# A change to a kernel

A Trainium2 kernel in raw Bass. Each change is traced through the code before it is run; then its result is given, and at the end why.

## The inputs

From the reference program:

~~~python
kernel_name = 'mk_gnn_preln_d1_gnn_r8_4a04e2'
_drawn_inputs = setup_inputs
def setup_inputs(seed: int=0):
    np.random.seed(seed)
    _w = jnp.asarray
    def _rec_inputs():
        import jax
        import jax.numpy as jnp
        _gk = jax.random.key(seed)
        x = -0.0003713 + 1 * jax.random.normal(jax.random.fold_in(_gk, 1), (12500, 128), jnp.float32)
        src = jax.random.randint(jax.random.fold_in(_gk, 2), (200000,), 0, 12500, jnp.int32)
        dst = jnp.minimum((12500 * jax.random.uniform(jax.random.fold_in(_gk, 3), (200000,)) ** 2.0).astype(jnp.int32), 99999)
        _o = jnp.argsort(dst, stable=True)
        src = src[_o]
        dst = dst[_o]
        edge_type_4 = jax.random.randint(jax.random.fold_in(_gk, 12), (200000,), 0, 4, jnp.int32)
        return (x, src, dst, edge_type_4)
    x, src, dst, edge_type_4 = _rec_inputs()
    def _L0_gnn_setup():
        import jax, jax.numpy as jnp
        import numpy as np
        N_NODES = 12500
        N_EDGES = 75000
        IN_FEATS = 128
        OUT_FEATS = 128
        N_ETYPES = 4
        key = jax.random.key(seed)
        k_x, k_ei, k_et, k_w, k_b = jax.random.split(key, 5)
        x = jax.random.normal(k_x, (N_NODES, IN_FEATS), dtype=jnp.float32)
        edge_index = jax.random.randint(k_ei, (2, N_EDGES), 0, N_NODES, dtype=jnp.int64)
        edge_types = jax.random.randint(k_et, (N_EDGES,), 0, N_ETYPES, dtype=jnp.int64)
        W = jax.random.normal(k_w, (N_ETYPES, IN_FEATS, OUT_FEATS), dtype=jnp.float32) * (1.0 / np.sqrt(IN_FEATS))
        b = jax.random.normal(k_b, (N_ETYPES, OUT_FEATS), dtype=jnp.float32) * 0.01
        return {'x': x, 'edge_index': edge_index, 'edge_types': edge_types, 'W': W, 'b': b}
    _L0_gnn_all = _L0_gnn_setup()
    _L0_gnn_in = {k: v for k, v in _L0_gnn_all.items() if k in ('W', 'b')}
    del _L0_gnn_all
    return {'x': x, 'src': src, 'dst': dst, 'edge_type_4': edge_type_4, 'L0_gnn_W': _L0_gnn_in['W'], 'L0_gnn_b': _L0_gnn_in['b']}
def setup_inputs(seed=0):
    import zlib
    import numpy as np
    out = dict(_drawn_inputs(seed))
    spreads = {}
    factors = {'L0_gnn_b': 2.754}
    for name, (base, spread) in spreads.items():
        noise = np.random.default_rng([zlib.crc32(name.encode()), seed]).standard_normal(out[name].shape)
        drawn = base * np.exp(spread * noise) if base else spread * noise
        out[name] = jnp.asarray(drawn.astype(out[name].dtype))
    for name, factor in factors.items():
        out[name] = (out[name] * factor).astype(out[name].dtype)
    return out
~~~

## The kernel

This version passes the check below. Parts that the changes do not touch are left out, as marked.

~~~python
import concourse.bass as bass
import numpy as np
from concourse import mybir
F32 = mybir.dt.float32
I32 = mybir.dt.int32
ALU = mybir.AluOpType
ACT = mybir.ActivationFunctionType
AX = mybir.AxisListType
P = 128
EPS = 1e-5
SB_TILES = 8
SLOTS = 5
BANKS = 4
LAG = 3
EARLY_SBS = 15
EARLY_ROUNDS = 2
NARROW_ROUNDS = 2
GROUP = 14
STATS_STEPS = 7
LATE_ROUNDS = 2
STORE = 4
Y_SLOTS = 7
EARLY_LEAD = 8
DIRECT = 1
def gnn_program(nc, x, src, dst, etype, w, b, out, table):
# ... lines 26 to 43 left out
    early_tiles = EARLY_SBS * SB_TILES
# ... lines 45 to 53 left out
    def sb(name, shape, dt=F32):
        return nc.alloc_sbuf_tensor(name, shape, dt)
    def ps(name, shape):
        return nc.alloc_psum_tensor(name, shape, F32)
    def sem(name):
        return nc.alloc_semaphore(name)
# ... lines 60 to 64 left out
    node_iota = sb("node_iota", [P, P])
# ... lines 66 to 92 left out
    stage = sb("stage", [P, Y_SLOTS * ydim + 4 * P])
# ... lines 94 to 99 left out
    flat_early = early_x[:, :, :].rearrange("p t f -> p (t f)")
    freed = NARROW_ROUNDS * SB_TILES
    e_stats = sb("e_stats", [P, SB_TILES, 6])
# ... lines 103 to 107 left out
    e_h = stage[:, 0:SB_TILES * d].rearrange("p (t f) -> p t f", f=d)
# ... lines 109 to 113 left out
    early_onehot = stage[:, key_end:key_end + SB_TILES * P].rearrange("p (t n) -> p t n", n=P)
    assert key_end + SB_TILES * P <= Y_SLOTS * ydim + 4 * P
    type_mask = sb("type_mask", [P, SB_TILES, P])
# ... lines 117 to 119 left out
    own_messages = sb("messages", [P, SLOTS - 1, SB_TILES, d])
    own_onehot = sb("onehot", [P, SB_TILES, P])
    shared = [lists[:, k * SB_TILES:(k + 1) * SB_TILES, :].bitcast(F32) for k in range(SLOTS)]
    messages = [own_messages[:, k, :, :] for k in range(SLOTS - 1)] + [shared[SLOTS - 1]]
    onehots = [own_onehot[:, :, :]] + shared[0:SLOTS - 1]
    ps_y = ps("ps_y", [P, 2, 512])
    ps_sum = ps("ps_sum", [P, BANKS, 512])
    ps_t = ps_sum[:, BANKS - 2:BANKS, :]
    ps_i = ps("ps_i", [P, 4, P])
    ps_node = ps("ps_node", [P, P])
# ... lines 130 to 142 left out
    own_steps = sem("own_steps")
# ... lines 144 to 163 left out
    last_window_added = sem("last_window_added")
# ... lines 165 to 173 left out
    y_done = sem("y_done")
    y_ready = sem("y_ready")
    y_stored = [sem(f"y_stored{k}") for k in range(Y_SLOTS)]
    slot_free = [sem(f"slot_free{k}") for k in range(SLOTS)]
    gathered = [sem(f"gathered{k}") for k in range(SLOTS)]
    early_gathered = sem("early_gathered")
    e_stats_taken = sem("e_stats_taken")
    e_mean_var_ready = sem("e_mean_var_ready")
    e_std_ready = sem("e_std_ready")
    e_rstd_ready = sem("e_rstd_ready")
    e_norm_ready = sem("e_norm_ready")
    e_h_ready = sem("e_h_ready")
    e_mask_ready = sem("e_mask_ready")
    e_used = sem("e_used")
    key_onehot_ready = sem("key_onehot_ready")
    key_onehot_free = sem("key_onehot_free")
    h_sums_ready = sem("h_sums_ready")
    onehot_ready = [sem(f"onehot_ready{half}") for half in range(2)]
    first_half_done = sem("first_half_done")
    pair_done = sem("pair_done")
    pair_added = sem("pair_added")
    stored = sem("stored")
    flat_ranges = ranges[:, :, :].rearrange("p c s -> p (c s)")
    flat_rows = table_row[:, :, :].rearrange("p c t -> p (c t)")
    flat_dst = dst_col[:, :, :].rearrange("p c t -> p (c t)")
    flat_acc = acc[:, :, :].rearrange("p n f -> p (n f)")
    flat_shift = shift[:, :, :].rearrange("p g n -> p (g n)")
    flat_rstd = rstd[:, :, :].rearrange("p g n -> p (g n)")
    w_flat = w_sb[:, :, :].rearrange("i t o -> i (t o)")
    table_rows = table.rearrange("n (t f) -> (n t) f", f=d)
    chunk_edges = P * P
    max_pairs = full_sbs * node_tiles + node_tiles
    def halves(tiles):
        return (0, -(-tiles // 2)), (-(-tiles // 2), tiles)
    def wait(eng, signal, value):
        if not isinstance(value, int) or value > 0:
            eng.wait_ge(signal, value)
    def load_windows(eng, s):
        reg = eng.alloc_register(f"{eng.engine.name}_windows_{nc.next_id()}")
        eng.reg_load([reg], flat_ranges[0:1, bass.ds(s * 4 + 3, 1)])
        return eng.snap(reg, min_val=1, max_val=node_tiles), [reg]
    def counter(eng, name, start=0):
        reg = eng.alloc_register(f"{eng.engine.name}_{name}")
        eng.reg_mov(reg, start)
        return reg, lambda: eng.snap(reg, min_val=start, max_val=max_pairs + start)
    def groups_of(eng, group):
        group(0, False)
        with eng.Fori(1, groups - 1) as g:
            group(g, False)
        group(groups - 1, True)
    with nc.Block() as block:
        @block.sync
        def _(sp):
            lists = ((src_rows, src), (type_rows, etype), (dst_rows, dst))
            def load_chunks(rows, dram, a, z, signal):
                sp.dma_start(rows[:, a:z, :], dram[a * chunk_edges:z * chunk_edges].rearrange("(c r e) -> r c e", r=P, e=P)
                             ).then_inc(signal, 16)
# ... lines 231 to 235 left out
            for rows, dram in lists:
                load_chunks(rows, dram, 2, full_chunks, loaded_edges)
                at = full_chunks * chunk_edges
                sp.dma_start(rows[0:tail_rows, full_chunks, :],
                             dram[at:at + tail_rows * P].rearrange("(r e) -> r e", e=P)).then_inc(loaded_edges, 16)
                at += tail_rows * P
                sp.dma_start(rows[tail_rows:tail_rows + 1, full_chunks, 0:edge_tail],
                             dram[at:at + edge_tail].rearrange("(r e) -> r e", r=1)).then_inc(loaded_edges, 16)
            def sp_group(g, tiles):
                if tiles:
                    wait(sp, loaded_x_rest, g * 16)
                    at = (g + 2) * GROUP
                    sp.dma_start(flat_acc[:, bass.ds(at * d, tiles * d)].rearrange("p (n f) -> p n f", f=d),
                                 x[bass.ds(at * P, tiles * P), :].rearrange("(n p) f -> p n f", p=P)).then_inc(loaded_x_rest, 16)
                for i in range(GROUP):
                    n = g * GROUP + i
                    sp.wait_ge(y_ready, n + 3)
                    sp.dma_start(table[bass.ds(n * P, P), :], y[:, i % Y_SLOTS, :]).then_inc(y_stored[i % Y_SLOTS], 16)
# ... lines 254 to 267 left out
        def _(pool):
# ... lines 269 to 281 left out
            for t in range(DIRECT):
                pool.indirect_dma_start(early_x[:, t, :], None, x,
                                        bass.IndirectOffsetOnAxis(ap=src_direct[:, t:t + 1], axis=0)).then_inc(early_gathered, 16)
            pool.wait_ge(early_cols, 1)
            for t in range(DIRECT, early_tiles):
# ... lines 287 to 289 left out
                pool.indirect_dma_start(early_x[:, t, :], None, x,
                                        bass.IndirectOffsetOnAxis(ap=src_col[:, t:t + 1], axis=0)).then_inc(early_gathered, 16)
            for k in range(Y_SLOTS):
                pool.wait_ge(y_stored[k], 16 * node_tiles // Y_SLOTS)
            pool.wait_ge(index_cols, groups + 1)
            pool.wait_ge(lohi_ready, 2 * groups)
            def gather(i, k, tiles=SB_TILES):
                wait(pool, slot_free[k], i)
                at = (EARLY_SBS + i * SLOTS + k) * SB_TILES
                for t in range(tiles):
                    rows = edge_tail if at + t == full_edge_tiles else P
                    pool.indirect_dma_start(
                        messages[k][0:rows, t, :], None, table_rows,
                        bass.IndirectOffsetOnAxis(ap=flat_rows[0:rows, at + t:at + t + 1], axis=0)).then_inc(gathered[k], 16)
            for i in range(rounds):
                for k in range(SLOTS):
# ... lines 306 to 308 left out
        def _(act):
            def load_x(a, z, signal):
                act.dma_start(acc[:, a:z, :], x[a * P:z * P, :].rearrange("(n p) f -> p n f", p=P)).then_inc(signal, 16)
            act.dma_start(src_direct[:, :], src[0:DIRECT * P].rearrange("(p t) -> p t", t=DIRECT)).then_inc(loaded_direct, 16)
            load_x(0, GROUP, loaded_x[0])
            act.dma_start(w_sb[:, :, :], w.rearrange("t i o -> i t o")).then_inc(loaded_w, 16)
            act.dma_start(bias[:, :], b.rearrange("(a t) o -> a (t o)", a=1).broadcast_to([P, ydim])).then_inc(loaded_w, 16)
            load_x(GROUP, 2 * GROUP, loaded_x[1])
            act.wait_ge(dve_consts, 3)
            act.dma_start(acc[0:node_tail, full_node_tiles, :], x[full_node_tiles * P:n_nodes, :]).then_inc(loaded_x_tail, 16)
            act.dma_start(b_rows[0:n_types, :], b).then_inc(loaded_b, 16)
            def make_std(g):
                act.wait_ge(mean_var_ready, (g + 1) * GROUP)
                nc.scalar.activation(std[:, g, :] if isinstance(g, int) else std[:, bass.ds(g, 1), :].rearrange("p a n -> p (a n)"),
                                     mean_var[:, :, 1], ACT.Sqrt,
                                     bias=eps[:, 0:1]).then_inc(std_ready, 1)
            def make_h(n, k):
                act.wait_ge(h_transposed, n)
                nc.scalar.activation(h[:, k, :], flat_acc[:, bass.ds(n * d, d)], ACT.Relu,
                                     bias=flat_shift[:, bass.ds(n, 1)],
                                     scale=flat_rstd[:, bass.ds(n, 1)]).then_inc(h_ready, 1)
            def index_columns(g):
                act.wait_ge(index_transposed, (g + 1) * 4)
                nc.scalar.copy(table_row[:, bass.ds(g * 2, 2), :], ps_i[:, 0:2, :])
                nc.scalar.copy(dst_col[:, bass.ds(g * 2, 2), :], ps_i[:, 2:4, :]).then_inc(index_cols, 1)
            make_std(0)
            act.wait_ge(norm_ready, 1)
            nc.scalar.activation(h[:, 0, :], acc[:, 0, :], ACT.Relu, bias=flat_shift[:, 0:1],
                                 scale=flat_rstd[:, 0:1]).then_inc(h_ready, 1)
            def act_group(g, last):
                for i in range(GROUP):
                    n = g * GROUP + i
# ... lines 341 to 346 left out
                    act.wait_ge(y_done, n + 1)
                    nc.scalar.copy(h_t[:, i % 2, :], ps_t[:, i % 2, 0:P]).then_inc(h_t_ready, 1)
                    if i == STATS_STEPS + 2 and not last:
                        make_std(g + 1)
                index_columns(g)
            groups_of(act, act_group)
            act.wait_ge(ranges_ready, 16)
            pair_reg, pair = counter(act, "early_pair")
            with act.Fori(0, EARLY_SBS) as i:
                act.wait_ge(e_mean_var_ready, (i + 1) * SB_TILES)
                nc.scalar.activation(e_std[:, :], e_mean_var[:, :, 1], ACT.Sqrt, bias=eps[:, 0:1]).then_inc(e_std_ready, 1)
                act.wait_ge(e_norm_ready, i + 1)
                act.wait_ge(e_used, i + 1)
                for t in range(SB_TILES):
                    nc.scalar.activation(e_h[:, t, :], flat_early[:, bass.ds((i * SB_TILES + t) * d, d)], ACT.Relu,
                                         bias=e_shift[:, t:t + 1], scale=e_rstd[:, t:t + 1]).then_inc(e_h_ready, 1)
                windows, regs = load_windows(act, i)
                with act.Fori(0, windows):
                    p = pair()
                    act.wait_ge(key_onehot_free, p * (SB_TILES // 2) + (SB_TILES // 2 + 4))
                    nc.scalar.copy(h_sums[:, :, :], ps_y[:, 0, :].rearrange("f (t n) -> f t n", n=P))
                    nc.scalar.copy(edge_counts[:, :], ps_y[:, 1, 0:P]).then_inc(h_sums_ready, 1)
                    act.reg_add(pair_reg, pair_reg, 1)
                for r in regs:
# ... lines 371 to 388 left out
        def _(dve):
            nc.vector.memset(eps[:, :], EPS).then_inc(dve_consts, 1)
            nc.vector.memset(acc[:, full_node_tiles:node_tiles + 1, :], 0.0).then_inc(dve_consts, 1)
            nc.vector.memset(b_rows[:, :], 0.0).then_inc(dve_consts, 1)
            nc.vector.memset(type_mask[:, :, :], 0.0).then_inc(mask_cleared, 1)
            nc.vector.memset(dst_rows[:, full_chunks:chunks, :], pad_dst).then_inc(pads_set, 1)
            nc.vector.memset(src_rows[:, full_chunks:chunks, :], 0).then_inc(pads_set, 1)
# ... lines 396 to 398 left out
            dve.wait_ge(early_transposed, 1)
            nc.vector.tensor_copy(src_col[:, :], ps_i[:, 0, 0:early_tiles]).then_inc(early_cols, 1)
            dve.wait_ge(loaded_first, 3 * 16)
            nc.vector.tensor_copy(early_f[:, 1, :], type_rows[:, 0, :]).then_inc(early_f_ready, 1)
            dve.sem_inc(y_ready, 2)
            def take_stats(g, i):
                n = g * GROUP + i
                nc.vector.bn_stats(stats[:, i, :], flat_acc[:, bass.ds(n * d, d)]).then_inc(stats_taken, 1)
            def join_stats(i):
                nc.vector.bn_aggr(mean_var[:, i, :], stats[:, i, :]).then_inc(mean_var_ready, 1)
            def make_norm(g):
                dve.wait_ge(std_ready, g + 1)
                nc.vector.reciprocal(rstd[:, bass.ds(g, 1), :], std[:, bass.ds(g, 1), :]).then_inc(rstd_ready, 1)
                dve.wait_ge(rstd_ready, g + 1)
                nc.vector.scalar_tensor_tensor(out=shift[:, bass.ds(g, 1), :], in0=mean_var[:, :, 0].unsqueeze(1),
                                               scalar=-1.0, in1=rstd[:, bass.ds(g, 1), :],
                                               op0=ALU.mult, op1=ALU.mult).then_inc(norm_ready, 1)
            index_steps = (STATS_STEPS + 1, STATS_STEPS + 2, STATS_STEPS + 4, STATS_STEPS + 5)
            def index_to_f32(g, part):
                two = bass.ds(g * 2, 2)
                if part == 0:
# ... lines 420 to 422 left out
                    nc.vector.scalar_tensor_tensor(out=index_f[:, 0:2, :], in0=src_rows[:, two, :], scalar=float(n_types),
                                                   in1=type_rows[:, two, :], op0=ALU.mult, op1=ALU.add).then_inc(index_f_ready, 1)
                elif part == 1:
                    nc.vector.tensor_scalar(index_f[:, 2:4, :], dst_rows[:, two, :], 1.0 / P, None, ALU.mult).then_inc(index_f_ready, 1)
                else:
                    nc.vector.tensor_reduce(lohi[:, part - 2, two], dst_rows[:, two, :], AX.X,
# ... lines 429 to 436 left out
            dve.wait_ge(loaded_w, 32)
            def dve_group(g, last):
                first = isinstance(g, int) and g == 0
                if first:
# ... lines 441 to 444 left out
                for i in range(GROUP):
# ... lines 446 to 456 left out
                    dve.wait_ge(y_done, n + 3)
                    nc.vector.tensor_tensor(y[:, i % Y_SLOTS, :], ps_y[:, i % 2, :], bias[:, :], ALU.add).then_inc(y_ready, 1)
                    for m in joined:
                        join_stats(m)
# ... lines 461 to 464 left out
            for m, op in enumerate((ALU.min, ALU.max)):
                nc.vector.tensor_reduce(lohi_sb[:, m, :], ps_t[0:chunks, m, 0:P].rearrange("c (s t) -> c s t", t=SB_TILES),
                                        AX.X, op).then_inc(own_steps, 1)
            nc.vector.memset(ranges_by_chunk[:, :, :], 0).then_inc(own_steps, 1)
            dve.wait_ge(own_steps, 3)
            nc.vector.tensor_scalar(ranges_by_chunk[:, :, 2], lohi_sb[:, 0, :], P.bit_length() - 1, None,
                                    ALU.arith_shift_right).then_inc(own_steps, 1)
            nc.vector.tensor_tensor(ranges_by_chunk[:, :, 0], lohi_sb[:, 1, :], lohi_sb[:, 0, :], ALU.subtract).then_inc(own_steps, 1)
            dve.wait_ge(own_steps, 5)
            nc.vector.scalar_tensor_tensor(out=ranges_by_chunk[:, :, 1], in0=ranges_by_chunk[:, :, 2], scalar=-float(P),
                                           in1=lohi_sb[:, 0, :], op0=ALU.mult, op1=ALU.add).then_inc(own_steps, 1)
            nc.vector.tensor_scalar(ranges_by_chunk[:, :, 0], ranges_by_chunk[:, :, 0], P.bit_length() - 1, None,
                                    ALU.arith_shift_right).then_inc(own_steps, 1)
            dve.wait_ge(own_steps, 7)
            nc.vector.tensor_scalar_add(ranges_by_chunk[:, :, 3], ranges_by_chunk[:, :, 0], 1.0).then_inc(ranges_made, 1)
            nc.vector.memset(ps_sum[:, :, 0:d], 0.0).then_inc(pair_added, 1)
            dve.wait_ge(early_transposed, 2)
            nc.vector.tensor_copy(type_col[:, :], ps_i[:, 0, 0:early_tiles]).then_inc(own_steps, 1)
            dve.wait_ge(own_steps, 8)
            dve.wait_ge(index_cols, groups + 1)
            dve.wait_ge(consts, 6)
            nc.vector.scalar_tensor_tensor(out=key_col[:, :], in0=type_col[:, :], scalar=float(type_step),
                                           in1=dst_col[:, 0, 0:early_tiles], op0=ALU.mult, op1=ALU.add).then_inc(own_steps, 1)
            nc.vector.tensor_scalar(scaled_iota[:, :], node_iota[:, :], 1.0 / P, None, ALU.mult).then_inc(masks, 1)
            nc.vector.tensor_scalar(key_iota[:, :, :], key_iota[:, :, :], 1.0 / P, None, ALU.mult).then_inc(masks, 1)
            nc.vector.tensor_scalar(next_tile[:, :], own_tile[:, :], -1.0, 1.0, ALU.mult, ALU.add).then_inc(masks, 1)
            dve.wait_ge(own_steps, 9)
            dve.wait_ge(ranges_ready, 16)
            for k in range(Y_SLOTS):
                dve.wait_ge(y_stored[k], 16 * node_tiles // Y_SLOTS)
            low_tiles = flat_ranges.rearrange("p (s k) -> p s k", k=4)[:, :, 2]
            nc.vector.tensor_reduce(cut[:, 0:1], low_tiles[:, late_sb - LAG:], AX.X, ALU.min).then_inc(cut_steps, 1)
            nc.vector.tensor_reduce(cut[:, 2:3], low_tiles[:, full_sbs - LAG + 1:], AX.X, ALU.min).then_inc(cut_steps, 1)
            dve.wait_ge(cut_steps, 2)
            for n in (0, 2):
                nc.vector.tensor_scalar(cut[:, n:n + 1], cut[:, n:n + 1], STORE.bit_length() - 1, None, ALU.arith_shift_right).then_inc(cut_steps, 1)
            dve.wait_ge(cut_steps, 4)
            nc.vector.tensor_scalar_add(cut[:, 1:2], cut[:, 0:1], 1.0).then_inc(cut_ready, 1)
            nc.vector.tensor_tensor(cut[:, 3:4], cut[:, 2:3], cut[:, 0:1], ALU.subtract).then_inc(cut_steps, 1)
            dve.wait_ge(cut_steps, 5)
            nc.vector.tensor_scalar_add(cut[:, 3:4], cut[:, 3:4], 1.0).then_inc(cut_ready, 1)
            dve.wait_ge(early_gathered, 16 * early_tiles)
            dve.sem_inc(key_onehot_free, 4)
            dve.wait_ge(h_ready, node_tiles)
            dve.wait_ge(mask_cleared, 1)
            dve.wait_ge(masks, 3)
            pair_reg, pair = counter(dve, "pair", 1)
            p_reg, early_count = counter(dve, "early_pair")
            needed_reg = dve.alloc_register("dve_pairs_needed")
            low_reg, _ = counter(dve, "low")
            low_regs = [counter(dve, f"low_{n}_before")[0] for n in range(1, LAG + 1)]
            tile_reg, _ = counter(dve, "tile")
            place_reg, _ = counter(dve, "place")
            add_tile_reg, _ = counter(dve, "add_tile")
            add_place_reg, _ = counter(dve, "add_place")
            def place_and_tile(low, place_reg, at_reg):
                dve.reg_alu(place_reg, low, P - 1, ALU.bitwise_and)
                dve.reg_alu(at_reg, low, place_reg, ALU.subtract)
            def add_sums(place_reg, at_reg, bank, signal):
                place = dve.snap(place_reg, min_val=0, max_val=P - 1)
                at = dve.snap(at_reg, min_val=0, max_val=(node_tiles - 1) * P)
                sums = ps_sum[:, bank, 0:d]
                for n, mine in enumerate((own_tile, next_tile)):
                    rows = flat_acc[:, bass.ds(at + n * d, d)]
                    ins = nc.vector.scalar_tensor_tensor(out=rows, in0=sums, scalar=mine[:, bass.ds(place, 1)], in1=rows,
                                                         op0=ALU.mult, op1=ALU.add)
                ins.then_inc(signal, 1)
            def pairs_needed():
                return dve.snap(needed_reg, min_val=1, max_val=max_pairs + LAG)
            def make_onehot(s, home, tiles, tile, needed):
                for half, (a, z) in enumerate(halves(tiles)):
                    dve.wait_ge(pair_done if half else first_half_done, needed)
                    nc.vector.scalar_tensor_tensor(
                        out=home[:, a:z, :],
                        in0=ps_node[:, :].unsqueeze(1).broadcast_to([P, z - a, P]),
                        scalar=node_iota[:, bass.ds(tile, 1)],
                        in1=flat_dst[:, bass.ds(s * SB_TILES + a, z - a)].unsqueeze(2).broadcast_to([P, z - a, P]),
                        op0=ALU.add, op1=ALU.is_equal).then_inc(onehot_ready[half], 1)
            def next_pair(q):
                dve.wait_ge(pair_done, q)
                place_and_tile(low_regs[LAG - 1], add_place_reg, add_tile_reg)
                add_sums(add_place_reg, add_tile_reg, bass.ds((q + 1) % BANKS, 1), pair_added)
                for n in range(LAG - 1, 0, -1):
                    dve.reg_mov(low_regs[n], low_regs[n - 1])
                dve.reg_mov(low_regs[0], low_reg)
                dve.reg_add(needed_reg, pair_reg, LAG)
                dve.reg_add(pair_reg, pair_reg, 1)
            def superblock(s, home, tiles, keys=0):
                windows_reg = dve.alloc_register(f"dve_windows_{nc.next_id()}")
                dve.reg_load([place_reg, tile_reg, windows_reg], flat_ranges[0:1, bass.ds(s * 4 + 1, 3)])
                windows = dve.snap(windows_reg, min_val=1, max_val=node_tiles)
                place = dve.snap(place_reg, min_val=0, max_val=P - 1)
                dve.reg_alu(low_reg, tile_reg, P, ALU.mult)
                dve.reg_add(low_reg, low_reg, place_reg)
                dve.reg_mov(needed_reg, 1)
                with dve.Fori(0, windows):
                    q, needed = pair(), pairs_needed()
                    tile = dve.snap(tile_reg, min_val=0, max_val=node_tiles - 1)
                    dve.wait_ge(pair_added, q)
                    nc.vector.scalar_tensor_tensor(out=ps_node[:, :], in0=node_iota[:, :], scalar=node_iota[:, bass.ds(place, 1)],
                                                   in1=scaled_iota[:, :], op0=ALU.is_lt, op1=ALU.add).then_inc(places_made, 1)
                    if keys:
                        nc.vector.scalar_tensor_tensor(out=ps_i[:, :, :], in0=node_iota[:, :].unsqueeze(1).broadcast_to([P, n_types, P]),
                                                       scalar=node_iota[:, bass.ds(place, 1)], in1=key_iota[:, :, :],
                                                       op0=ALU.is_lt, op1=ALU.add).then_inc(key_places_made, 1)
                    dve.wait_ge(places_made, q)
                    make_onehot(s, home, tiles, tile, needed)
                    if keys:
                        p = early_count()
                        dve.wait_ge(key_places_made, p + 1)
                        for u in range(tiles // 2):
                            dve.wait_ge(key_onehot_free, p * (tiles // 2) + (u + 5 - keys))
                            nc.vector.scalar_tensor_tensor(
                                out=key_homes[u % keys],
                                in0=ps_key.unsqueeze(1).broadcast_to([P, 2, ydim]),
                                scalar=node_iota[:, bass.ds(tile, 1)],
                                in1=key_col[:, bass.ds(s * SB_TILES + 2 * u, 2)].unsqueeze(2).broadcast_to([P, 2, ydim]),
                                op0=ALU.add, op1=ALU.is_equal).then_inc(key_onehot_ready, 1)
                        dve.reg_add(p_reg, p_reg, 1)
                    next_pair(q)
                    dve.reg_add(tile_reg, tile_reg, 1)
                    dve.reg_add(low_reg, low_reg, P)
                dve.free_register(windows_reg)
            def settled_windows():
                dve.wait_ge(pair_added, pair())
                dve.sem_inc(windows_summed, 1)
            def finish_windows():
                last = pair()
                places = [dve.alloc_register(f"dve_last_place_{n}") for n in range(LAG)]
                ats = [dve.alloc_register(f"dve_last_at_{n}") for n in range(LAG)]
                for n in range(LAG):
                    place_and_tile(low_regs[LAG - 1 - n], places[n], ats[n])
                for n in range(LAG):
                    dve.wait_ge(pair_done, last + n)
                    dve.wait_ge(pair_added, last)
                    wait(dve, last_window_added, n)
                    add_sums(places[n], ats[n], bass.ds((last + (1 + n)) % BANKS, 1), last_window_added)
                dve.wait_ge(last_window_added, LAG)
                dve.sem_inc(windows_summed, 1)
            def early_rows(i):
                for t in range(SB_TILES):
                    nc.vector.bn_stats(e_stats[:, t, :], flat_early[:, bass.ds((i * SB_TILES + t) * d, d)]).then_inc(e_stats_taken, 1)
                dve.wait_ge(e_stats_taken, (i + 1) * SB_TILES)
                dve.wait_ge(e_used, i + 1)
                nc.vector.tensor_tensor(
                    type_mask[:, :, 0:n_types], node_iota[:, 0:n_types].unsqueeze(1).broadcast_to([P, SB_TILES, n_types]),
                    type_col[:, bass.ds(i * SB_TILES, SB_TILES)].unsqueeze(2).broadcast_to([P, SB_TILES, n_types]),
                    ALU.is_equal).then_inc(e_mask_ready, 1)
                for t in range(SB_TILES):
                    nc.vector.bn_aggr(e_mean_var[:, t, :], e_stats[:, t, :]).then_inc(e_mean_var_ready, 1)
            def early_norm(i):
                dve.wait_ge(e_std_ready, i + 1)
                nc.vector.reciprocal(e_rstd[:, :], e_std[:, :]).then_inc(e_rstd_ready, 1)
                dve.wait_ge(e_rstd_ready, i + 1)
                nc.vector.scalar_tensor_tensor(out=e_shift[:, :], in0=e_mean_var[:, :, 0], scalar=-1.0,
                                               in1=e_rstd[:, :], op0=ALU.mult, op1=ALU.mult).then_inc(e_norm_ready, 1)
            def early_round(i, keys):
                s = EARLY_SBS + i * (EARLY_ROUNDS * SLOTS)
                for m in range(EARLY_ROUNDS * SLOTS):
                    superblock(s + m, onehots[m % SLOTS], SB_TILES)
                    if m == LAG:
                        early_rows(i)
                    elif m == 2 * LAG:
                        early_norm(i)
                superblock(i, early_onehot, SB_TILES, keys)
# ... lines 630 to 633 left out
            def table_rounds(a, z):
                with dve.Fori(a, z) as i:
                    for k in range(SLOTS):
                        superblock(EARLY_SBS + i * SLOTS + k, onehots[k], SB_TILES)
# ... lines 638 to 644 left out
        def _(pe):
            pe.wait_ge(consts, 2)
            pe.wait_ge(early_f_ready, 1)
            nc.tensor.transpose(ps_i[:, 0, :], early_f[:, 0, :], ident[:, :]).then_inc(early_transposed, 1)
            def transpose_h(n, k):
                pe.wait_ge(h_ready, n + 1)
                nc.tensor.transpose(ps_t[:, k, 0:P], h[:, k, :], ident[:, :]).then_inc(h_transposed, 1)
            def pe_group(g, last):
                for i in range(GROUP):
                    n = g * GROUP + i
# ... lines 655 to 657 left out
                    pe.wait_ge(y_ready, n + 1)
                    nc.tensor.matmul(ps_y[:, i % 2, :], h_t[:, i % 2, :], w_flat, start=True, stop=True).then_inc(y_done, 1)
                    if i == GROUP - 2:
                        pe.wait_ge(index_f_ready, (g + 1) * 2)
                        pe.wait_ge(index_cols, g + 1)
                        for m in range(4):
                            nc.tensor.transpose(ps_i[:, m, :], index_f[:, m, :], ident[:, :]).then_inc(index_transposed, 1)
            pe.sem_inc(h_transposed, 1)
            pe.sem_inc(y_done, 2)
# ... lines 667 to 673 left out
            for m in range(2):
                nc.tensor.transpose(ps_t[0:chunks, m, 0:P], lohi[:, m, :], ident[:, :]).then_inc(lohi_transposed, 1)
            pe.wait_ge(early_f_ready, 2)
            pe.wait_ge(index_cols, groups + 1)
            nc.tensor.transpose(ps_i[:, 0, :], early_f[:, 1, :], ident[:, :]).then_inc(early_transposed, 1)
            pe.wait_ge(loaded_b, 16)
            pe.wait_ge(ranges_ready, 16)
            pe.wait_ge(y_ready, node_tiles + 2)
            pe.sem_inc(first_half_done, LAG)
            pe.sem_inc(pair_done, LAG)
            pe.sem_inc(e_used, 1)
            pair_reg, pair = counter(pe, "pair", 1)
            first_reg = pe.alloc_register("pe_first_pair")
            p_reg, early_count = counter(pe, "early_pair")
            def pairs_done_since(signal):
                pe.wait_ge(pair_done, pe.snap(first_reg, min_val=1, max_val=max_pairs + 1) + (LAG - 1))
                pe.sem_inc(signal, 1)
            def superblock(s, k, tiles, needed, frees, at_once=False):
                windows, regs = load_windows(pe, s)
                pe.reg_mov(first_reg, pair_reg)
                with pe.Fori(0, windows):
                    q = pair()
                    pe.wait_ge(gathered[k], needed)
                    pe.wait_ge(pair_added, q)
                    for half, (a, z) in enumerate(halves(tiles)):
                        pe.wait_ge(onehot_ready[half], q)
                        for t in range(a, z):
                            ins = nc.tensor.matmul(ps_sum[:, bass.ds(q % BANKS, 1), 0:d], onehots[k][:, t, :], messages[k][:, t, :],
                                                   start=(t == 0), stop=(t == tiles - 1))
                        ins.then_inc(pair_done if half else first_half_done, 1)
                    pe.reg_add(pair_reg, pair_reg, 1)
                if frees is not None:
                    pairs_done_since(slot_free[frees])
                if at_once:
                    nc.tensor.matmul(ps_mark, release[:, 0:1], release[:, 0:1], start=True, stop=True).then_inc(slot_free[k], 1)
                for r in regs:
                    pe.free_register(r)
            def early_superblock(i, keys):
                windows, regs = load_windows(pe, i)
                with pe.Fori(0, windows):
                    q, p = pair(), early_count()
                    pe.wait_ge(e_mask_ready, i + 1)
                    for half, (a, z) in enumerate(halves(SB_TILES)):
                        pe.wait_ge(onehot_ready[half], q)
                        for t in range(a, z):
                            ins = nc.tensor.matmul(ps_y[:, 1, 0:P], type_mask[:, t, :], early_onehot[:, t, :],
                                                   start=(t == 0), stop=(t == SB_TILES - 1))
                        if half == 0:
                            ins.then_inc(first_half_done, 1)
                    pe.wait_ge(e_h_ready, (i + 1) * SB_TILES)
                    for u in range(SB_TILES // 2):
                        pe.wait_ge(key_onehot_ready, p * (SB_TILES // 2) + (u + 1))
                        for t in range(2):
                            ins = nc.tensor.matmul(ps_y[:, 0, :], e_h[:, 2 * u + t, :], key_homes[u % keys][:, t, :],
                                                   start=(u == 0 and t == 0), stop=(u == SB_TILES // 2 - 1 and t == 1))
                        ins.then_inc(key_onehot_free, 1)
                    pe.wait_ge(pair_added, q)
                    pe.wait_ge(h_sums_ready, p + 1)
                    for t in range(n_types):
                        nc.tensor.matmul(ps_sum[:, bass.ds(q % BANKS, 1), 0:d], h_sums[:, t, :], w_sb[:, t, :],
                                         start=(t == 0), stop=False)
                    nc.tensor.matmul(ps_sum[:, bass.ds(q % BANKS, 1), 0:d], edge_counts[:, :], b_rows[:, :],
                                     start=False, stop=True).then_inc(pair_done, 1)
                    pe.reg_add(pair_reg, pair_reg, 1)
                    pe.reg_add(p_reg, p_reg, 1)
# ... lines 739 to 741 left out
            def table_round(i, first_frees, early_next=False):
                for k in range(SLOTS):
                    superblock(EARLY_SBS + i * SLOTS + k, k, SB_TILES, (i + 1) * (16 * SB_TILES), k - 1 if k else first_frees, early_next and k == SLOTS - 1)
# ... lines 745 to 753 left out
_INS = ["x", "src", "dst", "edge_type_4", "L0_gnn_W", "L0_gnn_b"]
def kernel(**inputs):
# ... lines 756 to 759 left out
    for name in _INS:
        a = np.ascontiguousarray(inputs[name])
        arrays[f"in_{name}"] = a
        args.append(nc.dram_tensor(f"in_{name}", a.shape, mybir.dt.from_np(a.dtype), kind="ExternalInput").ap())
    n_nodes, d = inputs["x"].shape
    n_types = inputs["L0_gnn_W"].shape[0]
    args.append(nc.dram_tensor("out", (n_nodes, d), F32, kind="ExternalOutput").ap())
    rows = -(-n_nodes // P) * P
    args.append(nc.dram_tensor("message_table", (rows, n_types * d), F32).ap())
# ... lines 769 to 772 left out
~~~

## The check

Each version is built for the chip and then run in the instruction-level simulator with its race detector on. The run must end, and the outputs must be finite and agree with the reference within bounds. A version can fail by a data race, a semaphore race, a deadlock, NaN or inf, wrong values, a read of memory that it has not written, or a refusal by the build. The simulator fills memory that was never written with NaN and refuses most reads of bytes that still belong to an earlier tile.

## Change 1, to the kernel above

~~~diff
--- before.py
+++ after.py
@@ -177,6 +177,7 @@
     slot_free = [sem(f"slot_free{k}") for k in range(SLOTS)]
     gathered = [sem(f"gathered{k}") for k in range(SLOTS)]
     early_gathered = sem("early_gathered")
+    e_rows_ready = sem("e_rows_ready")
     e_stats_taken = sem("e_stats_taken")
     e_mean_var_ready = sem("e_mean_var_ready")
     e_std_ready = sem("e_std_ready")
@@ -188,8 +189,7 @@
     key_onehot_ready = sem("key_onehot_ready")
     key_onehot_free = sem("key_onehot_free")
     h_sums_ready = sem("h_sums_ready")
-    onehot_ready = [sem(f"onehot_ready{half}") for half in range(2)]
-    first_half_done = sem("first_half_done")
+    onehot_ready = sem("onehot_ready")
     pair_done = sem("pair_done")
     pair_added = sem("pair_added")
     stored = sem("stored")
@@ -203,8 +203,6 @@
     table_rows = table.rearrange("n (t f) -> (n t) f", f=d)
     chunk_edges = P * P
     max_pairs = full_sbs * node_tiles + node_tiles
-    def halves(tiles):
-        return (0, -(-tiles // 2)), (-(-tiles // 2), tiles)
     def wait(eng, signal, value):
         if not isinstance(value, int) or value > 0:
             eng.wait_ge(signal, value)
@@ -350,15 +348,18 @@
                         make_std(g + 1)
                 index_columns(g)
             groups_of(act, act_group)
+            act.wait_ge(early_gathered, 16 * early_tiles)
             act.wait_ge(ranges_ready, 16)
             pair_reg, pair = counter(act, "early_pair")
             with act.Fori(0, EARLY_SBS) as i:
+                act.wait_ge(e_used, i + 1)
+                nc.scalar.copy(e_h[:, :, :].rearrange("p t f -> p (t f)"),
+                               flat_early[:, bass.ds(i * (SB_TILES * d), SB_TILES * d)]).then_inc(e_rows_ready, 1)
                 act.wait_ge(e_mean_var_ready, (i + 1) * SB_TILES)
                 nc.scalar.activation(e_std[:, :], e_mean_var[:, :, 1], ACT.Sqrt, bias=eps[:, 0:1]).then_inc(e_std_ready, 1)
                 act.wait_ge(e_norm_ready, i + 1)
-                act.wait_ge(e_used, i + 1)
                 for t in range(SB_TILES):
-                    nc.scalar.activation(e_h[:, t, :], flat_early[:, bass.ds((i * SB_TILES + t) * d, d)], ACT.Relu,
+                    nc.scalar.activation(e_h[:, t, :], e_h[:, t, :], ACT.Relu,
                                          bias=e_shift[:, t:t + 1], scale=e_rstd[:, t:t + 1]).then_inc(e_h_ready, 1)
                 windows, regs = load_windows(act, i)
                 with act.Fori(0, windows):
@@ -476,11 +477,13 @@
             nc.vector.tensor_scalar(ranges_by_chunk[:, :, 0], ranges_by_chunk[:, :, 0], P.bit_length() - 1, None,
                                     ALU.arith_shift_right).then_inc(own_steps, 1)
             dve.wait_ge(own_steps, 7)
-            nc.vector.tensor_scalar_add(ranges_by_chunk[:, :, 3], ranges_by_chunk[:, :, 0], 1.0).then_inc(ranges_made, 1)
+            nc.vector.tensor_scalar_add(ranges_by_chunk[:, :, 3], ranges_by_chunk[:, :, 0], 1.0).then_inc(own_steps, 1)
+            dve.wait_ge(own_steps, 8)
+            nc.vector.tensor_scalar(ranges_by_chunk[:, :, 0], ranges_by_chunk[:, :, 2], float(d), None, ALU.mult).then_inc(ranges_made, 1)
             nc.vector.memset(ps_sum[:, :, 0:d], 0.0).then_inc(pair_added, 1)
             dve.wait_ge(early_transposed, 2)
             nc.vector.tensor_copy(type_col[:, :], ps_i[:, 0, 0:early_tiles]).then_inc(own_steps, 1)
-            dve.wait_ge(own_steps, 8)
+            dve.wait_ge(own_steps, 9)
             dve.wait_ge(index_cols, groups + 1)
             dve.wait_ge(consts, 6)
             nc.vector.scalar_tensor_tensor(out=key_col[:, :], in0=type_col[:, :], scalar=float(type_step),
@@ -488,7 +491,7 @@
             nc.vector.tensor_scalar(scaled_iota[:, :], node_iota[:, :], 1.0 / P, None, ALU.mult).then_inc(masks, 1)
             nc.vector.tensor_scalar(key_iota[:, :, :], key_iota[:, :, :], 1.0 / P, None, ALU.mult).then_inc(masks, 1)
             nc.vector.tensor_scalar(next_tile[:, :], own_tile[:, :], -1.0, 1.0, ALU.mult, ALU.add).then_inc(masks, 1)
-            dve.wait_ge(own_steps, 9)
+            dve.wait_ge(own_steps, 10)
             dve.wait_ge(ranges_ready, 16)
             for k in range(Y_SLOTS):
                 dve.wait_ge(y_stored[k], 16 * node_tiles // Y_SLOTS)
@@ -511,15 +514,11 @@
             pair_reg, pair = counter(dve, "pair", 1)
             p_reg, early_count = counter(dve, "early_pair")
             needed_reg = dve.alloc_register("dve_pairs_needed")
-            low_reg, _ = counter(dve, "low")
-            low_regs = [counter(dve, f"low_{n}_before")[0] for n in range(1, LAG + 1)]
+            at_reg, _ = counter(dve, "at")
+            place_reg, _ = counter(dve, "place")
             tile_reg, _ = counter(dve, "tile")
-            place_reg, _ = counter(dve, "place")
-            add_tile_reg, _ = counter(dve, "add_tile")
-            add_place_reg, _ = counter(dve, "add_place")
-            def place_and_tile(low, place_reg, at_reg):
-                dve.reg_alu(place_reg, low, P - 1, ALU.bitwise_and)
-                dve.reg_alu(at_reg, low, place_reg, ALU.subtract)
+            at_regs = [counter(dve, f"at_{n}_pairs_back")[0] for n in range(1, LAG + 1)]
+            place_regs = [counter(dve, f"place_{n}_pairs_back")[0] for n in range(1, LAG + 1)]
             def add_sums(place_reg, at_reg, bank, signal):
                 place = dve.snap(place_reg, min_val=0, max_val=P - 1)
                 at = dve.snap(at_reg, min_val=0, max_val=(node_tiles - 1) * P)
@@ -532,31 +531,30 @@
             def pairs_needed():
                 return dve.snap(needed_reg, min_val=1, max_val=max_pairs + LAG)
             def make_onehot(s, home, tiles, tile, needed):
-                for half, (a, z) in enumerate(halves(tiles)):
-                    dve.wait_ge(pair_done if half else first_half_done, needed)
-                    nc.vector.scalar_tensor_tensor(
-                        out=home[:, a:z, :],
-                        in0=ps_node[:, :].unsqueeze(1).broadcast_to([P, z - a, P]),
-                        scalar=node_iota[:, bass.ds(tile, 1)],
-                        in1=flat_dst[:, bass.ds(s * SB_TILES + a, z - a)].unsqueeze(2).broadcast_to([P, z - a, P]),
-                        op0=ALU.add, op1=ALU.is_equal).then_inc(onehot_ready[half], 1)
+                dve.wait_ge(pair_done, needed)
+                nc.vector.scalar_tensor_tensor(
+                    out=home[:, 0:tiles, :],
+                    in0=ps_node[:, :].unsqueeze(1).broadcast_to([P, tiles, P]),
+                    scalar=node_iota[:, bass.ds(tile, 1)],
+                    in1=flat_dst[:, bass.ds(s * SB_TILES, tiles)].unsqueeze(2).broadcast_to([P, tiles, P]),
+                    op0=ALU.add, op1=ALU.is_equal).then_inc(onehot_ready, 1)
             def next_pair(q):
                 dve.wait_ge(pair_done, q)
-                place_and_tile(low_regs[LAG - 1], add_place_reg, add_tile_reg)
-                add_sums(add_place_reg, add_tile_reg, bass.ds((q + 1) % BANKS, 1), pair_added)
+                add_sums(place_regs[LAG - 1], at_regs[LAG - 1], bass.ds((q + 1) % BANKS, 1), pair_added)
                 for n in range(LAG - 1, 0, -1):
-                    dve.reg_mov(low_regs[n], low_regs[n - 1])
-                dve.reg_mov(low_regs[0], low_reg)
+                    dve.reg_mov(at_regs[n], at_regs[n - 1])
+                    dve.reg_mov(place_regs[n], place_regs[n - 1])
+                dve.reg_mov(at_regs[0], at_reg)
+                dve.reg_mov(place_regs[0], place_reg)
                 dve.reg_add(needed_reg, pair_reg, LAG)
                 dve.reg_add(pair_reg, pair_reg, 1)
             def superblock(s, home, tiles, keys=0):
                 windows_reg = dve.alloc_register(f"dve_windows_{nc.next_id()}")
-                dve.reg_load([place_reg, tile_reg, windows_reg], flat_ranges[0:1, bass.ds(s * 4 + 1, 3)])
+                dve.reg_load([at_reg, place_reg, tile_reg, windows_reg], flat_ranges[0:1, bass.ds(s * 4, 4)])
                 windows = dve.snap(windows_reg, min_val=1, max_val=node_tiles)
                 place = dve.snap(place_reg, min_val=0, max_val=P - 1)
-                dve.reg_alu(low_reg, tile_reg, P, ALU.mult)
-                dve.reg_add(low_reg, low_reg, place_reg)
-                dve.reg_mov(needed_reg, 1)
+                dve.reg_add(needed_reg, pair_reg, 1)
+                dve.reg_alu(needed_reg, needed_reg, 1, ALU.logical_shift_right)
                 with dve.Fori(0, windows):
                     q, needed = pair(), pairs_needed()
                     tile = dve.snap(tile_reg, min_val=0, max_val=node_tiles - 1)
@@ -583,27 +581,24 @@
                         dve.reg_add(p_reg, p_reg, 1)
                     next_pair(q)
                     dve.reg_add(tile_reg, tile_reg, 1)
-                    dve.reg_add(low_reg, low_reg, P)
+                    dve.reg_add(at_reg, at_reg, d)
                 dve.free_register(windows_reg)
             def settled_windows():
                 dve.wait_ge(pair_added, pair())
                 dve.sem_inc(windows_summed, 1)
             def finish_windows():
                 last = pair()
-                places = [dve.alloc_register(f"dve_last_place_{n}") for n in range(LAG)]
-                ats = [dve.alloc_register(f"dve_last_at_{n}") for n in range(LAG)]
-                for n in range(LAG):
-                    place_and_tile(low_regs[LAG - 1 - n], places[n], ats[n])
                 for n in range(LAG):
                     dve.wait_ge(pair_done, last + n)
                     dve.wait_ge(pair_added, last)
                     wait(dve, last_window_added, n)
-                    add_sums(places[n], ats[n], bass.ds((last + (1 + n)) % BANKS, 1), last_window_added)
+                    add_sums(place_regs[LAG - 1 - n], at_regs[LAG - 1 - n], bass.ds((last + (1 + n)) % BANKS, 1), last_window_added)
                 dve.wait_ge(last_window_added, LAG)
                 dve.sem_inc(windows_summed, 1)
             def early_rows(i):
+                dve.wait_ge(e_rows_ready, i + 1)
                 for t in range(SB_TILES):
-                    nc.vector.bn_stats(e_stats[:, t, :], flat_early[:, bass.ds((i * SB_TILES + t) * d, d)]).then_inc(e_stats_taken, 1)
+                    nc.vector.bn_stats(e_stats[:, t, :], e_h[:, t, :]).then_inc(e_stats_taken, 1)
                 dve.wait_ge(e_stats_taken, (i + 1) * SB_TILES)
                 dve.wait_ge(e_used, i + 1)
                 nc.vector.tensor_tensor(
@@ -679,7 +674,6 @@
             pe.wait_ge(loaded_b, 16)
             pe.wait_ge(ranges_ready, 16)
             pe.wait_ge(y_ready, node_tiles + 2)
-            pe.sem_inc(first_half_done, LAG)
             pe.sem_inc(pair_done, LAG)
             pe.sem_inc(e_used, 1)
             pair_reg, pair = counter(pe, "pair", 1)
@@ -695,12 +689,11 @@
                     q = pair()
                     pe.wait_ge(gathered[k], needed)
                     pe.wait_ge(pair_added, q)
-                    for half, (a, z) in enumerate(halves(tiles)):
-                        pe.wait_ge(onehot_ready[half], q)
-                        for t in range(a, z):
-                            ins = nc.tensor.matmul(ps_sum[:, bass.ds(q % BANKS, 1), 0:d], onehots[k][:, t, :], messages[k][:, t, :],
-                                                   start=(t == 0), stop=(t == tiles - 1))
-                        ins.then_inc(pair_done if half else first_half_done, 1)
+                    pe.wait_ge(onehot_ready, q)
+                    for t in range(tiles):
+                        ins = nc.tensor.matmul(ps_sum[:, bass.ds(q % BANKS, 1), 0:d], onehots[k][:, t, :], messages[k][:, t, :],
+                                               start=(t == 0), stop=(t == tiles - 1))
+                    ins.then_inc(pair_done, 1)
                     pe.reg_add(pair_reg, pair_reg, 1)
                 if frees is not None:
                     pairs_done_since(slot_free[frees])
@@ -713,13 +706,10 @@
                 with pe.Fori(0, windows):
                     q, p = pair(), early_count()
                     pe.wait_ge(e_mask_ready, i + 1)
-                    for half, (a, z) in enumerate(halves(SB_TILES)):
-                        pe.wait_ge(onehot_ready[half], q)
-                        for t in range(a, z):
-                            ins = nc.tensor.matmul(ps_y[:, 1, 0:P], type_mask[:, t, :], early_onehot[:, t, :],
-                                                   start=(t == 0), stop=(t == SB_TILES - 1))
-                        if half == 0:
-                            ins.then_inc(first_half_done, 1)
+                    pe.wait_ge(onehot_ready, q)
+                    for t in range(SB_TILES):
+                        nc.tensor.matmul(ps_y[:, 1, 0:P], type_mask[:, t, :], early_onehot[:, t, :],
+                                         start=(t == 0), stop=(t == SB_TILES - 1))
                     pe.wait_ge(e_h_ready, (i + 1) * SB_TILES)
                     for u in range(SB_TILES // 2):
                         pe.wait_ge(key_onehot_ready, p * (SB_TILES // 2) + (u + 1))
~~~

### Trace

1. The diff, hunk by hunk.
 - New semaphore `e_rows_ready`. The pair `onehot_ready[0..1]` becomes one semaphore, and `first_half_done` and `halves` go.
 - ACT: a wait on `early_gathered`. The `e_used` wait moves up. A new copy goes `flat_early` -> `e_h` (SBUF `stage[:, 0:SB_TILES * d]`), and the Relu then works in place on `e_h`.
 - DVE ranges: column 3 now increments `own_steps`. A new `tensor_scalar` writes column 0 = column 2 * d and increments `ranges_made`. The `own_steps` thresholds move from 8, 9 to 9, 10.
 - DVE registers: `low_*` is replaced by `at_reg`/`place_reg` and three-deep histories of each.
 - `make_onehot` becomes one instruction. `needed_reg` starts at `(pair + 1) >> 1`. `reg_load` takes four words.
 - `finish_windows` uses the histories directly.
 - `early_rows` reads `e_h` after `e_rows_ready`.
 - PE: one `onehot_ready` wait per pair, no `first_half_done`.

2. `own_steps` counts. Two reduces and a memset give 3, shift and subtract 5, place and shift 7, column 3 gives 8, `type_col` 9, `key_col` 10. The waits are 3, 5, 7, 8, 9, 10, so each names the full sum. Column 0 is read by the column 3 instruction and overwritten only after `dve.wait_ge(own_steps, 8)`. Column 2 has been complete since the wait for 5. `ranges_made` still rises by 1, after all four columns are complete.

3. Meaning of column 0. It used to be windows-1 and is now tile*128. Printed readers: `load_windows` takes column 3, `low_tiles` column 2, and DVE's `reg_load` now takes columns 0..3 as at, place, tile, windows. Tile 97 gives 12416, exact in fp32 and equal to the `at` bound `(node_tiles-1)*P`. This closes.

4. Address history. The old `low` = tile*128 + place, with `at = low - (low & 127)` = tile*128. The new `at_reg` is the same number and steps by d = 128 = P. At pair q, `add_sums` uses entry LAG-1, the window of pair q-3, then the shift runs n = 2, 1, then entry 0 takes pair q. For q = 1, 2, 3 the entries are 0, and the zeroed banks 2, 3, 0 are added to tile 0, as before. At the end n = 0, 1, 2 uses entries 2, 1, 0 with banks (last+1+n)%4. For last = 5 these are banks 2, 3, 0, holding pairs 2, 3, 4, with `last` being the next pair number. The order matches.

5. Does the new `needed` allow a one-hot to be overwritten while PE reads it? `pair_done` starts at 3, and pair q makes it q+3. At the first window of a superblock `needed` = (q+1)>>1: q = 1 gives 1, q = 10 gives 5, q = 101 gives 51. `next_pair(q-1)` already waited `pair_done >= q-1`, so pair q-4 is complete. A home recurs after at least SLOTS = 5 superblocks, each with at least one window, so its last reader is pair q-5 or older. For later windows `needed` = (q-1)+3, which is the previous pair complete. The value never exceeds what can arrive and stays at least 1, so `snap(min_val=1)` holds.

6. Can waiting for the whole previous pair hang? Pair q needs `pair_added >= q`, given by `next_pair(q-1)`, and `onehot_ready >= q`, given once per pair. In an early pair the key one-hots are all emitted before `next_pair(q)`. The old second half also waited on `pair_done`, so no cycle is added.

7. `e_rows_ready`. ACT increments once per i and DVE waits i+1. ACT's copy needs `e_used >= i+1`, which `early_rows` also needed before its mask. For i = 0 PE gives it with `pe.sem_inc(e_used, 1)`. For i = 14 ACT must have finished the windows of 13, whose inputs DVE has already issued. No cycle shows. `early_superblock` and its release of `e_used` are partly left out.

8. In-place Relu. The copy writes `e_h`, and DVE `bn_stats` reads it after `e_rows_ready`. `bn_aggr` follows `e_stats_taken >= (i+1)*8`, and ACT waits `e_mean_var_ready` and `e_norm_ready` before overwriting. So the read by DVE and the ACT read-after-write are both ordered. A copy of 1024 fp32 from SBUF to SBUF is legal on ACT. Its source `early_x` is complete after `act.wait_ge(early_gathered, 16 * early_tiles)`, the full total.

9. Who last used the bytes of `e_h` before the first copy? `e_h = stage[:, 0:SB_TILES * d]` is columns 0..1023. `stage` has `Y_SLOTS * ydim + 4 * P` = 7*512 + 512 = 4096 columns, sized for seven y slots and four P-wide blocks. The line binding `y` is left out. If y starts at 0, `e_h` covers y slots 0 and 1; if the four blocks come first, it covers slot 0. With ydim = 512 a y slot is touched in both layouts.

10. The last readers of those slots are the SP stores `sp.dma_start(table[...], y[:, i % Y_SLOTS, :]).then_inc(y_stored[i % Y_SLOTS], 16)`. There are 98 node tiles in groups of 14. In the last group n = 91 is i = 7, slot 0, and n = 92 is slot 1. Their completion is `y_stored[0]` and `y_stored[1]` reaching 16*98/7 = 224.

11. Which printed waits reach 224? Pool waits for it after its early gathers, and DVE waits for it before the cut steps. In the old code ACT's first write of `e_h` came after `e_norm_ready >= 1`, which DVE signals after those waits. The store was therefore ordered before the write.

12. In the new code the copy for i = 0 is preceded by `early_gathered` (1920), `ranges_ready` (16) and `e_used >= 1`. Test each one.
 - `early_gathered`: Pool issues the early gathers before its own `y_stored` waits, so it carries none of them. Three lines of that loop are left out.
 - `e_used`: PE raises it after `pe.wait_ge(y_ready, node_tiles + 2)`. That says DVE wrote y of tile 97, not that SP's stores have read it. DVE's refill of slot 6 for n = 97 needs only the store of n = 90, on another semaphore.
 - `ranges_ready`: it follows `ranges_made`, from DVE work placed before DVE's `y_stored` waits. The issuing lines are left out. DVE waits `y_stored` separately right after `ranges_ready`, which points to the latter not covering it. Were the ranges transfer queued on SP behind the stores, the Trainium skill's DMA page says completion is not FIFO per issuing engine.

13. `e_mean_var_ready` and `e_norm_ready` do carry DVE's `y_stored` waits, but both now stand after the copy. `act.wait_ge(e_mean_var_ready, ...)` follows `nc.scalar.copy(e_h...)`. Nothing printed orders ACT's write of stage columns 0..1023 after the DMA read of y for n = 91 (and 92 when y starts at 0).

14. Later trips. For i = 1 the copy waits `e_used >= 2`, and ACT has meanwhile passed `e_norm_ready`, so the y stores are long ordered. The exposure is the first trip alone.

15. Weighing. The registers, column 0, the merged one-hot semaphores and `needed` all hold. The fault is the first `e_h` copy against the last y stores out of the same SBUF bytes, which lost the ordering that `e_norm_ready` used to bring. It is an SBUF write against an unordered DMA read, met before any early superblock. The reservation is the unseen lines, which could make `ranges_ready` cover `y_stored`. A data race is the forecast.

Verdict before the run: it fails with a data race (chance of passing: 24 in 100).

### Result

The version failed with a data race.

~~~text
RaceCondition: Single-core race (core 0)
WRITE(stage) without proper synchronization with prior op READ(stage) that updates y_stored0 to 224, but this WRITE only waited on y_stored0 >= 208. The prior op is SDMA packets on HWDGE queue of SP (qSPDynamicHW) engines 0,1,2,3,4,5,6,7,8,9,10,11,12,13,14,15 (#109 on engine 0).
Prior Instruction I-386 :  SP DMACopy out=[dt.float32@message_table_set:R[SP_tmp_384][[512, 128], [1, 512]], R64[SP_bcreg1_lo:SP_bcreg1_hi]] in=[dt.float32@stage_set:[[4096, 128], [1, 512]], R64[SP_bcreg1_lo:SP_bcreg1_hi]] queue=qSPDynamicHW mode=Copy oob_is_err=True cce_op=AluOpType.bypass single_packet=False ant_dge_precooked=True  update:S[y_stored0]+=16
Current Instruction I-5948 : ACT TensorCopy out=[dt.float32@stage_set:[[4096, 128], [1, 1024]]] in=[dt.float32@early_x_set:R[Activation_tmp_5953][[15360, 128], [1, 1024]]]  update:S[e_rows_ready]++1
~~~

## Trying a fix

Steps 9 to 13 found this fault. ACT's `e_rows_ready` copy (I-5948) writes `stage` columns that SP's store (I-386) reads. That store, likely tile 91, brings `y_stored0` to 224; ACT is ordered only after 208. ACT must wait for the full stores itself.

~~~diff
--- before.py
+++ after.py
@@ -350,4 +350,6 @@
             groups_of(act, act_group)
             act.wait_ge(early_gathered, 16 * early_tiles)
+            for k in range(Y_SLOTS):
+                act.wait_ge(y_stored[k], 16 * node_tiles // Y_SLOTS)
             act.wait_ge(ranges_ready, 16)
             pair_reg, pair = counter(act, "early_pair")
~~~

Each slot has 14 stores, so 224 is its full total, and DVE and Pool already wait for it. ACT has issued all its table work by then, so no cycle appears. All seven slots are covered wherever `y` starts, and later trips follow in order. The in-place Relu, the `needed` values and the merged one-hot counts held in the trace. Left-out aliases of `stage` or `early_x` remain a small risk, outweighed by the closed edge. Chance of passing: 88 in 100.

The patched version passed the check.

The run confirms that the waits for 224 on `y_stored` close the reported race and that ACT does not deadlock on them; the patched version was not run on a chip. The patch cures the fault and keeps the change. Waiting on all seven slots is wider than a 1024-column copy needs, and it gives up any overlap of that copy with the other slots' last stores. No single slot's wait was tested alone. The section's "ACT must wait for the full stores itself" is too strict: a signal from an engine that has itself waited for them would also order the copy, as `e_norm_ready` did before the change.

## Why change 1 failed

The deciding rule comes from the message and the Trainium skill's DMA page: only the full completion count shows that a DMA has finished. A signal that the source was filled says nothing of the DMA's read of it. Before the change, ACT's first write of `e_h` stood behind `e_mean_var_ready` and `e_norm_ready`, which DVE signals after its own full waits on the stores.

On a chip the store could read early x rows instead of y and put them in the message table. The long early gathers may often hide this (not run).

The trace in hindsight. The forecast was right, and by the reported cause; steps 10 to 13 decided it and hold. The result settles one doubt that rested on left-out lines: in step 12, `ranges_ready` did not cover the last store. It leaves open which of the two layouts in step 9 is real, since slot 0 is overlapped in both. The overlap with slot 1 (tile 92) that step 13 adds is not named in the message, and the patched version waits for every slot, so it does not tell the layouts apart. Step 7's view of the release of `e_used` still rests partly on unseen lines, though the patched version with that handshake passed.

To carry over. When a write into a reused buffer is moved ahead of waits in its own queue, list what those waits carried indirectly, here the last DMA reads out of the same bytes, and check that a remaining wait covers their full completion count.
